# A change to a kernel

A Trainium2 kernel in raw Bass. Each change is traced through the code before it is run; then its result is given, and at the end why.

## The inputs

The reference program's inputs, by name, type and shape:

~~~text
L0_attn_x: float32 [4, 512, 256]
L0_attn_W_q: float32 [256, 256]
L0_attn_W_kv: float32 [256, 256]
L0_attn_W_o: float32 [256, 256]
L0_ffn_router_w: float32 [8, 256]
L0_ffn_w1: float32 [8, 256, 64]
L0_ffn_w2: float32 [8, 64, 256]
L0_ffn_w3: float32 [8, 256, 64]
L1_attn_Wq: float32 [256, 256]
L1_attn_bq: float32 [256]
L1_attn_Wk: float32 [256, 256]
L1_attn_bk: float32 [256]
L1_attn_Wv: float32 [256, 256]
L1_attn_bv: float32 [256]
L1_attn_Wg: float32 [256, 256]
L1_attn_bg: float32 [256]
L1_ffn_gate_w: float32 [256, 8]
L1_ffn_w1: float32 [8, 256, 1024]
L1_ffn_b1: float32 [8, 1024]
L1_ffn_w2: float32 [8, 1024, 256]
L1_ffn_b2: float32 [8, 256]
L1_ffn_wd: float32 [8, 256, 32]
L1_ffn_wu: float32 [8, 32, 256]
L1_ffn_sw1: float32 [256, 1024]
L1_ffn_sb1: float32 [1024]
L1_ffn_sw2: float32 [1024, 256]
L1_ffn_sb2: float32 [256]
L1_ffn_swd: float32 [256, 32]
L1_ffn_swu: float32 [32, 256]
~~~

## The kernel

This version passes the check below. Parts that the changes do not touch are left out, as marked.

~~~python
from contextlib import ExitStack
import numpy as np
import concourse.bass as bass
from concourse import mybir
ALU = mybir.AluOpType
ACT = mybir.ActivationFunctionType
AX = mybir.AxisListType
F32, F16, BF16, U32 = mybir.dt.float32, mybir.dt.float16, mybir.dt.bfloat16, mybir.dt.uint32
P = 128
NSEQ, SEQ, D = 4, 512, 256
T = NSEQ * SEQ
NT = T // P
TPS = SEQ // P
HT = NT // 2
KC = D // P
# ... lines 16 to 18 left out
C0 = E * FF0 // P
HID = 1024
HC = HID // P
RANK = 32
# ... lines 23 to 25 left out
WS = 64.0
LORA = 3 * RANK
# ... lines 28 to 30 left out
CHUNKS = NSEQ * C0
# ... lines 32 to 35 left out
U0, M0 = EARLY * UNITS, EARLY * TPS
U1, M1 = U0 + 2 * E * UNITS, M0 + E * ST
FINAL = ((0, 4), (4, 8), (8, 12), (12, 14), (14, 15), (15, 16))
# ... lines 39 to 47 left out
    def next(self):
        self.done += 1
        return self.trip * self.per + (self.base + self.done)
def build(nc, a, out):
    ctx = ExitStack()
    with ctx:
# ... lines 54 to 62 left out
        sqs, kvn, aq = ([big[0][:, (2 * m + c) * SEQ:(2 * m + c + 1) * SEQ] for c in range(n)]
                        for m, n in ((0, 4), (2, 2), (3, 2)))
        prods = [[big[1][:, (4 * q + m) * SEQ:(4 * q + m + 1) * SEQ] for m in range(4)] for q in range(2)]
        ffn = toks[2]
# ... lines 67 to 76 left out
        ffn0b = hlf[:, 4096:5120].bitcast(BF16).rearrange("p (c d) -> p c d", c=C0)
        hg = [hh[:, 0:C0, 0:SEQ], hlf[:, 0:C0 * SEQ].rearrange("p (c n) -> p c n", c=C0)]
        g3T = hh[:, C0:HC, :].rearrange("p c n -> p (c n)")[0:3 * E, 0:T].bitcast(BF16)
# ... lines 80 to 85 left out
        w2n = big[1][:, 0:1024].rearrange("p (c d) -> p c d", c=C0)
        eb16 = early[:, 0:2048].bitcast(BF16).rearrange("p (w c n) -> p w c n", w=2, c=C0)
# ... lines 88 to 108 left out
        wdf = big[2][:, 3456:4032].rearrange("p (k e r) -> p k e r", k=KC, e=E + 1)
        self32 = big[1][0:3 * E, 2560:3072].rearrange("p (c n) -> p c n", c=C0)
        wus = sb("wus", [LROWS, E + 1, D], F16)
        wdh = sb("wdh", [P, E + 1, KC, LORA], F16)
        wdl = sb("wdl", [P, E + 1, KC, LORA], F16)
# ... lines 114 to 128 left out
        sel = sb("sel", [3 * E, C0, P], BF16)
# ... lines 130 to 156 left out
        bank = [ctx.enter_context(nc.psum_tensor(f"bank{k}", [P, 512], F32)) for k in range(8)]
        xs_dram = nc.dram_tensor("xs_rows", (DUMP, 2 * D), F16, kind="Internal").ap()
        acc_dram = nc.dram_tensor("acc_rows", (ROWS, D), F32, kind="Internal").ap()
        def sem(name):
            return ctx.enter_context(nc.semaphore(name))
# ... lines 162 to 167 left out
        s_small_in = sem("small_in")
# ... lines 169 to 174 left out
        s_prep = sem("prep")
# ... lines 176 to 179 left out
        s_added = sem("added")
# ... lines 181 to 199 left out
        s_gate_diff = sem("gate_diff")
        s_gate_exp = sem("gate_exp")
        s_gate_parts = sem("gate_parts")
        s_gT_ready = sem("gT_ready")
        s_gT_set = sem("gT_set")
        s_proj_ready = sem("proj_ready")
        s_squares = sem("squares")
        s_summed = sem("summed")
        s_norms_ready = sem("norms_ready")
        s_log_made = sem("log_made")
# ... lines 210 to 216 stand in the diff
        s_up_ready = sem("up_ready")
        s_gate_up = sem("gate_up")
        s_silu_ready = sem("silu_ready")
        s_h_made = sem("h_made")
        s_hg_ready = sem("hg_ready")
        s_y0_ready = sem("y0_ready")
        s_y0_set = sem("y0_set")
        s_rows_hi = sem("rows_hi")
        s_rows_lo = sem("rows_lo")
        s_rows_stored = sem("rows_stored")
# ... lines 227 to 244 left out
        s_dve_link = sem("dve_link")
        s_pool_link = sem("pool_link")
# ... lines 247 to 284 left out
        def _(sp):
# ... lines 286 to 299 left out
            for b in range(NSEQ):
                sp.dma_start(x[:, b * TPS:(b + 1) * TPS, :],
# ... lines 302 to 308 left out
            for q in range(2):
                sp.dma_start(wuf[LORA + q:LORA + q + 1, :, :], a["b2"]).then_inc(s_small_in, 16)
            for q in range(3):
                sp.dma_start(wuf[q * RANK:(q + 1) * RANK, :, :],
                             a["wu"].rearrange("e r d -> r e d")).then_inc(s_small_in, 16)
            for k in range(KC):
                sp.dma_start(wdf[:, k, :, :], a["wd"][:, bass.ts(k,
                                                                 P), :].rearrange("e p r -> p e r")).then_inc(s_small_in, 16)
            sp.dma_start(w2n, kp(a["w2_0"])).then_inc(s_ffn0_in, 16)
            sp.dma_start(natural, kp(a["w13_0"])).then_inc(s_ffn0_in, 16)
            late = slice(1 + EARLY * SEQ, DUMP)
# ... lines 320 to 330 left out
            with sp.Fori(0, NSEQ) as b:
                sp.wait_ge(s_rows_lo, b + 1)
                sp.dma_start(xs_dram[bass.ds(b * SEQ + 1, SEQ), :].rearrange("(j p) d -> p j d", p=P),
                             xsp[:, bass.ts(b, TPS), :, :].rearrange("p j h d -> p j (h d)")).then_inc(s_rows_stored, 16)
# ... lines 335 to 343 left out
            def store_shared(b):
                sp.wait_ge(s_y_set, (b + 1) * TPS + free["y_set"])
                sp.dma_start(acc_rows(b * TPS, (b + 1) * TPS),
                             ffn[:, b * TPS:(b + 1) * TPS, :]).then_inc(s_shared_stored, 16)
# ... lines 348 to 362 left out
            for b in (NSEQ - 1, *range(NSEQ - 1)):
                sp.dma_start(ffn[:, b * TPS:(b + 1) * TPS, :],
                             acc_rows(b * TPS, (b + 1) * TPS)).then_inc(s_fin_in[b], 16)
# ... lines 366 to 371 left out
        def _(pool):
# ... lines 373 to 381 left out
            g.tensor_scalar(rwf[:, :, :, :], rwf[:, :, :, :], WS, None, ALU.mult).then_inc(s_pool_link, 1)
            pool.wait_ge(s_pool_link, link.next())
            g.tensor_copy(rwh, rwf[:, :, :, :]).then_inc(s_pool_link, 1)
            pool.wait_ge(s_pool_link, link.next())
            g.tensor_tensor(rwl, rwf[:, :, :, :], rwh,
                            ALU.subtract).then_inc(s_router_split, 1)
            pool.wait_ge(s_bias_in, 16)
            g.tensor_scalar(ab[:, 0:KC], ab[:, 0:KC], 1.0 / (WS * WS), None, ALU.mult)
            g.tensor_scalar(ab[:, KC:3 * KC], ab[:, KC:3 * KC], WS, None, ALU.mult).then_inc(s_bias_set, 1)
            pool.wait_ge(s_ident_in, 32)
            pool.wait_ge(s_consts_in, 7 * 16)
            g.tensor_copy(ident16[:, :], ident[:, :])
            g.tensor_copy(sel[:, :, :], self32)
# ... lines 395 to 427 stand in the diff
                pool.wait_ge(s_xn_ready, b * TPS + (NT + TPS))
                apart(pool)
                g.tensor_copy(xsp[:, seq, 0, :], xn[:, seq, :]).then_inc(s_rows_hi, 1)
                pool.wait_ge(s_rows_hi, b + 1)
                apart(pool)
                g.tensor_tensor(xsp[:, seq, 1, :], xn[:, seq, :], xsp[:, seq, 0, :],
                                ALU.subtract).then_inc(s_rows_lo, 1)
            pool.wait_ge(s_pos_copied, 1)
            g.memset(base[:, 0, :], 0.0).then_inc(s_pool_link, 1)
            pool.wait_ge(s_pool_link, link.next())
            for t in range(1, NT):
                g.tensor_tensor(base[:, t, :], base[:, t - 1, :], tot[:, t - 1, :], ALU.add).then_inc(s_pool_link, 1)
                pool.wait_ge(s_pool_link, link.next())
            posf = pos.rearrange("p t k e -> p t (k e)")
            ohf = oh[:, :, :, :].rearrange("p t k e -> p t (k e)")
            g.tensor_tensor(posf, posf, base, ALU.add).then_inc(s_pool_link, 1)
            pool.wait_ge(s_pool_link, link.next())
            g.tensor_tensor(posf, posf, ohf, ALU.mult).then_inc(s_pool_link, 1)
            pool.wait_ge(s_pool_link, link.next())
            half = E // 2
            while half > 1:
                g.tensor_tensor(pos[:, :, :, 0:half], pos[:, :, :, 0:half], pos[:, :, :, half:2 * half],
                                ALU.add).then_inc(s_pool_link, 1)
                pool.wait_ge(s_pool_link, link.next())
                half //= 2
            g.tensor_tensor(pk, pos[:, :, :, 0], pos[:, :, :, 1], ALU.add).then_inc(s_pool_link, 1)
            pool.wait_ge(s_pool_link, link.next())
            g.tensor_scalar(pk, pk, 1.0, None, ALU.subtract).then_inc(s_pk_ready, 1)
# ... lines 456 to 461 left out
            def scatter(e, q):
# ... lines 463 to 465 left out
                for c in range(ST):
                    pool.wait_ge(s_y_set, e * ST + (M0 + c + 1) + free["y_set"])
                    g.indirect_dma_start(acc_dram[:, :],
                                         bass.IndirectOffsetOnAxis(ap=row[:, c, e:e + 1], axis=0),
                                         ysb[q][:, c, :], None, compute_op=ALU.add).then_inc(s_y_added[q], 16)
# ... lines 471 to 481 left out
        def _(pe):
# ... lines 483 to 489 left out
            def transpose_xn(layer, h, between=None):
                for t in range(h * HT, (h + 1) * HT):
                    pe.wait_ge(s_xn_ready, t + layer * NT + 1)
                    pe.wait_ge(s_xT_lo, t + layer * NT + 1 - TPS + free["xT_lo"])
                    for k in range(KC):
                        last = nc.tensor.transpose(bank[t % TPS][:, k * P:(k + 1) * P], xn[:, t, k * P:(k + 1) * P],
                                                   ident[:, :])
                    last.then_inc(s_xT_ready, 1)
                    if between:
                        between(t - h * HT)
            def router(layer, k0):
                for t in range(NT):
                    dst = bank[k0][:, t * 2 * E:(t + 1) * 2 * E]
                    for k in range(KC):
                        mm(dst, tok(t, k, xTh), rwp[:, layer, k, :], start=(k == 0), stop=False)
                        last = mm(dst[:, 0:E], tok(t, k, xTl), rwh[:, layer, k, :], start=False, stop=(k == KC - 1))
# ... lines 506 to 508 left out
            def fold(g):
# ... lines 510 to 516 left out
                elif g < 3 * KC:
# ... lines 518 to 539 left out
            def norms(b, w):
                pe.wait_ge(s_summed, b * 2 + w + 1)
                mm(bank[4 + w][:, :], heads[:, :], sqs[2 * w], start=True, stop=True).then_inc(s_norms_ready, 1)
            def attend(b, h):
                pe.wait_ge(s_z_made, b + 1)
                if b > 0:
                    pe.wait_ge(s_s_set, (b - 1) * 2 + h + 1)
                for j in (2 * h, 2 * h + 1):
                    dst = bank[6 + h][:, (j % 2) * D:(j % 2 + 1) * D]
                    for m in range(3):
                        if m == 2:
                            pe.wait_ge(s_cross_ready, b + 1)
                        last = mm(dst, prods[b % 2][m][:, j * P:(j + 1) * P], cw[:, m, :], start=(m == 0), stop=(m == 2))
                last.then_inc(s_s0_ready, 1)
            def turn_gates():
                pe.wait_ge(s_gate_parts, 1)
                for b in range(NSEQ):
                    if b > 1:
                        pe.wait_ge(s_gT_set, b - 1)
                    for j in range(TPS):
                        last = nc.tensor.transpose(bank[6 + b % 2][0:3 * E, j * P:(j + 1) * P],
                                                   g3f[:, b * TPS + j, :, :].rearrange("p c e -> p (c e)"), ident[:, :])
                    last.then_inc(s_gT_ready, 1)
                pe.wait_ge(s_gT_set, NSEQ)
            def up(n):
                b, c = divmod(n, C0)
                cols = slice(b * SEQ, (b + 1) * SEQ)
# ... lines 567 to 582 left out
            def down(b, h):
                pe.wait_ge(s_hg_ready, (b + 1) * C0)
                if b > 0:
                    pe.wait_ge(s_y0_set, (b - 1) * 2 + h + 1)
                for j in (2 * h, 2 * h + 1):
                    for c in range(C0):
                        last = mm(bank[6 + h][:, (j % 2) * D:(j % 2 + 1) * D],
                                  hg[b % 2][:, c, j * P:(j + 1) * P], ffn0b[:, c, :], start=(c == 0), stop=(c == C0 - 1))
                last.then_inc(s_y0_ready, 1)
            pe.wait_ge(s_consts_in, 7 * 16)
            spectra(0)
            pe.wait_ge(s_lg_set, 1)
            norms(0, 0)
# ... lines 596 to 606 stand in the diff
            up(0)
            up(1)
            attend(NSEQ - 1, 0)
            attend(NSEQ - 1, 1)
            pe.wait_ge(s_s_set, 2 * NSEQ)
            for n in range(2, CHUNKS):
                up(n)
                if n > C0 and n % C0 in (1, 2):
                    down(n // C0 - 1, n % C0 - 1)
            for h in range(2):
# ... lines 617 to 622 left out
            pe.wait_ge(s_y0_set, 2 * NSEQ)
            def project1(b, c):
                n = b * KC + c
                for w, slot, used in ((0, c, s_k_copied), (1, 2 + c, s_kvprod), (3, 4, s_sig_ready), (2, 5, s_qg_made)):
                    pe.wait_ge(used, n + (1 if w < 2 else 2))
                    cs = slice(w * D + c * P, w * D + (c + 1) * P)
# ... lines 629 to 632 left out
            def turn_s(b, c):
# ... lines 634 to 638 left out
                for j in range(TPS):
# ... lines 640 to 668 left out
            def first_layer(n0, rhs_h, rhs_l, cols, e, w1, between=None):
                for u in range(UNITS):
                    pe.wait_ge(s_hi_ready, n0 + (u - 2) + free["hi_ready"])
                    for k in range(KC):
                        if u < HC:
                            wh, wl, m = w1[:, 0, k, u * P:(u + 1) * P], w1[:, 1, k, u * P:(u + 1) * P], P
                        else:
                            wh = wdh[:, bass.ds(e, 1), k, :].rearrange("p o r -> p (o r)")
                            wl = wdl[:, bass.ds(e, 1), k, :].rearrange("p o r -> p (o r)")
# ... lines 678 to 680 left out
                    if between:
                        between(u)
            def second_layer(m0, tiles, w2, e, units, parity):
                for c in range(tiles):
                    pe.wait_ge(s_y_set, m0 + (c - 1) + free["y_set"])
                    dst = bank[5 + parity(c)][:, 0:D]
                    ns = slice(c * P, (c + 1) * P)
# ... lines 688 to 692 left out
                    ins = mm(dst, a3[:, ns], wus[:, bass.ds(e, 1), :].rearrange("p o d -> p (o d)"),
                             start=False, stop=True)
                    ins.then_inc(s_y_ready, 1)
            def shared(b, n0, m0, w1, w2, between=None):
                first_layer(n0, lambda k: xTh[:, k, bass.ts(b, SEQ)], lambda k: xTl[:, k, bass.ts(b, SEQ)], SEQ, E,
                            w1, between)
                second_layer(m0, TPS, w2, E, lambda c: n0, lambda c: c % 2)
# ... lines 700 to 707 left out
            def expert(e, q, following):
                pe.wait_ge(s_xgT_set, e * ST + ST + free["xgT_set"])
                pe.wait_ge(s_w1_lo, e + 2)
                n0 = e * (2 * UNITS) + U0
                for h in range(2):
                    ns = slice(h * CAP, (h + 1) * CAP)
                    turn = (lambda u: turn_gathered(e + 1, 1 - q, u) if u < ST else None) if following and h == 1 else None
                    first_layer(n0 + h * UNITS, lambda k: xgT[q][:, 0, k, ns], lambda k: xgT[q][:, 1, k, ns], CAP,
                                e, w1p[q], turn)
                pe.wait_ge(s_w2_lo, e + 2)
                second_layer(e * ST + M0, ST, w2p[q], e, lambda c: n0 + (0 if (c + 1) * P <= CAP else UNITS),
# ... lines 719 to 725 stand in the diff
            pe.wait_ge(s_kvprod, NSEQ * KC + free["kvprod"])
            pe.wait_ge(s_sig_ready, NSEQ * KC + free["sig_ready"])
            pe.wait_ge(s_qg_made, NSEQ * KC + free["qg_made"])
            shared(0, 0, 0, w1p[1], w2p[1], lambda u: turn_s(NSEQ - 1, 1) if u == 2 else None)
            pe.wait_ge(s_te_ready, 1)
            pe.wait_ge(s_onehots, 1)
            spans = ((0, ((0, 0, P, 0),)), (1, ((0, P, 2 * P, 0),)),
                     (2, ((0, 2 * P, CAP, 0), (1, 0, P - CAP % P, CAP % P))),
                     (3, ((1, P - CAP % P, 2 * P - CAP % P, 0),)), (4, ((1, 2 * P - CAP % P, CAP, 0),)))
            for c, parts in spans:
# ... lines 736 to 741 left out
            for b in range(1, EARLY):
                shared(b, b * UNITS, b * TPS, w1p[1], w2p[1])
# ... lines 744 to 753 left out
            for n in range(NSEQ - EARLY):
                shared(n + EARLY, n * UNITS + U1, n * TPS + M1, w1p[0], w2p[0])
        @block.scalar
        def _(act):
            link = Links()
            fn = nc.scalar.activation
            def copy(dst, src, **kw):
                return fn(dst, src, ACT.Copy, **kw)
# ... lines 762 to 767 left out
            def deviations(layer, h):
                half = slice(h * HT, (h + 1) * HT)
                act.wait_ge(s_var_ready, 2 * layer + h + 1)
                fn(sd[:, half], var[:, half], ACT.Sqrt).then_inc(s_sd_ready, 1)
            def high(layer, t):
                act.wait_ge(s_xT_ready, layer * NT + t + 1)
                src = bank[t % TPS][:, 0:D].rearrange("p (k n) -> p k n", k=KC)
                if layer == 0:
                    copy(xTb[:, :, t * P:(t + 1) * P], src)
                copy(xTh[:, :, t * P:(t + 1) * P], src).then_inc(s_xT_hi, 1)
            def fold_high():
                act.wait_ge(s_fold_ready, 1)
                for k in range(KC):
                    copy(wp0[:, 0, k, :], bank[5 + k][:, :]).then_inc(s_fold_hi, 1)
                act.wait_ge(s_fold_ready, 2)
                copy(cw[:, 0, :], bank[7][:, 0:D])
                copy(cwi, bank[7][:, D:2 * D]).then_inc(s_cw_set, 1)
# ... lines 785 to 789 left out
            def norm_factors(b, w):
# ... lines 791 to 793 left out
                fn(rn[w], rn[w], ACT.Exp, scale=-0.5).then_inc(s_rn_ready, 1)
            def attention_out(b, h):
                act.wait_ge(s_s0_ready, b * 2 + h + 1)
                copy(s[:, b * TPS + 2 * h:b * TPS + 2 * h + 2, :],
                     bank[6 + h][:, :].rearrange("p (t d) -> p t d", t=2)).then_inc(s_s_set, 1)
            tables("natural_log_exp_and_others")
            for b in range(NSEQ):
                for c in range(2 * KC):
                    act.wait_ge(s_proj_ready, b * 2 * KC + c + 1)
                    fn(sqs[c], bank[c][:, :], ACT.Square).then_inc(s_squares, 1)
# ... lines 804 to 817 stand in the diff
                    fn(wut, wuf, ACT.Identity, scale=masks[0:LROWS, 0:1]).then_inc(s_wu_hi, 1)
# ... lines 819 to 824 stand in the diff
            def ffn_out(b, h):
                act.wait_ge(s_y0_ready, b * 2 + h + 1)
                fn(ffn[:, b * TPS + 2 * h:b * TPS + 2 * h + 2, :],
                   bank[6 + h][:, :].rearrange("p (t d) -> p t d", t=2), ACT.Silu).then_inc(s_y0_set, 1)
            tables("silu_and_others")
            gate_in(0)
            gate_in(1)
# ... lines 832 to 838 stand in the diff
                    ffn_out(n // C0 - 1, n % C0 - 2)
            tables("sqrt_and_others")
            deviations(1, 0)
            tables("silu_and_others")
            for h in range(2):
                ffn_out(NSEQ - 1, h)
            def split_high(n, q):
                act.wait_ge(s_stA_in, n * 16 + 32)
                copy(w1p[q][:, 0, :, :].rearrange("p k f -> p (k f)"), stA[:, :], scale=WS).then_inc(s_w1_hi, 1)
                act.wait_ge(s_stB_in, n * 16 + 16)
                copy(w2p[q][:, 0, :, :].rearrange("p k f -> p (k f)"), stB[:, :], scale=WS).then_inc(s_w2_hi, 1)
            for t in range(HT):
                high(1, t)
            def gates(b, c):
# ... lines 853 to 855 left out
                fn(kT[c], bank[c][:, :], ACT.Identity, bias=ab[:, c:c + 1],
                   scale=1.0 / (WS * WS * WS)).then_inc(s_k_copied, 1)
                act.wait_ge(s_kvq_ready, n * 4 + 3)
                act.wait_ge(s_qg_made, n - 1 + free["qg_made"])
                fn(sigT[c], bank[4][:, :], ACT.Sigmoid, bias=ab[:, 3 * KC + c:3 * KC + c + 1],
                   scale=1.0 / WS).then_inc(s_sig_ready, 1)
            def attended(b, c):
                act.wait_ge(s_s_turned, b * KC + (c + 1) + free["s_turned"])
                copy(s[:, bass.ts(b, TPS), c * P:(c + 1) * P],
                     bank[6 + c][:, :].rearrange("p (j d) -> p j d", j=TPS)).then_inc(s_s_copied, 1)
# ... lines 866 to 884 left out
            fn(gateb, lg2, ACT.Exp, scale=1.0 / WS).then_inc(s_prob_exp, 1)
            act.wait_ge(s_counts_ready, 1)
            copy(ybuf[:, 0:4 * E * NT], bank[7][:, :]).then_inc(s_pos_copied, 1)
# ... lines 888 to 894 left out
            def gelu_units(n0, col0, cols, e, between=None):
                for u in range(UNITS):
# ... lines 897 to 900 left out
                    if u < HC:
                        bias = b1[:, bass.ds(e, 1), u:u + 1].rearrange("p o c -> p (o c)")
                        fn(hf[u % 3][:, 0:cols], src[:, 0:cols], ACT.Gelu, bias=bias, scale=1.0 / WS)
                        ins = fn(hh[:, u, col0:col0 + cols], src[:, 0:cols], ACT.Gelu, bias=bias, scale=1.0 / WS)
                    else:
                        fn(hf[u % 3][0:LORA, 0:cols], src[0:LORA, 0:cols], ACT.Gelu, scale=1.0 / WS)
                        ins = fn(t16[:, 0:cols], src[0:LORA, 0:cols], ACT.Gelu, scale=1.0 / WS)
                    ins.then_inc(s_hi_ready, 1)
                    if between:
                        between(u)
            tables("gelu_and_others")
            act.wait_ge(s_b1_in, 16)
            for b in range(EARLY):
                act.wait_ge(s_y_ready, b * TPS + free["y_ready"])
# ... lines 915 to 924 left out
            for n in range(NSEQ - EARLY):
                act.wait_ge(s_y_ready, n * TPS + M1 + free["y_ready"])
                gelu_units(n * UNITS + U1, 0, SEQ, E)
            for t0, t1 in FINAL:
                if t0 < M0:
                    act.wait_ge(s_fin_in[t0 // TPS], 16)
                else:
                    act.wait_ge(s_y_set, t1 - M0 + M1 + free["y_set"])
                fn(ffn[:, t0:t1, :], ffn[:, t0:t1, :], ACT.Silu).then_inc(s_silu1, 1)
        @block.vector
        def _(dve):
            link = Links()
            v = nc.vector
# ... lines 938 to 944 stand in the diff
                                     x[:, bass.ds(b * TPS + j, 1), :].rearrange("p o d -> p (o d)"))
                ins.then_inc(s_stats_ready, 1)
            def variances(layer, h):
                half = slice(h * HT, (h + 1) * HT)
                dve.wait_ge(s_stats_ready, layer * NSEQ + (h + 1) * NSEQ // 2)
                for t in range(h * HT, (h + 1) * HT):
                    ins = v.bn_aggr(mv[:, t, :], stt[:, t, :])
                ins.then_inc(s_dve_link, 1)
                dve.wait_ge(s_dve_link, link.next())
                v.tensor_scalar(var[:, half], mv[:, half, 1], EPS, None, ALU.add).then_inc(s_var_ready, 1)
            def scales(layer, h):
                half = slice(h * HT, (h + 1) * HT)
                dve.wait_ge(s_sd_ready, 2 * layer + h + 1)
                v.reciprocal(rstd[:, half], sd[:, half]).then_inc(s_dve_link, 1)
                dve.wait_ge(s_dve_link, link.next())
            def normalise(t):
                v.tensor_scalar(xn[:, t, :], x[:, t, :], mv[:, t, 0:1], rstd[:, t:t + 1],
                                ALU.subtract, ALU.mult).then_inc(s_xn_ready, 1)
            def low(layer, t):
                dve.wait_ge(s_xT_hi, layer * NT + t + 1)
                v.tensor_tensor(xTl[:, :, t * P:(t + 1) * P],
                                bank[t % TPS][:, 0:D].rearrange("p (k n) -> p k n", k=KC),
                                xTh[:, :, t * P:(t + 1) * P], ALU.subtract).then_inc(s_xT_lo, 1)
            def bcast(m, shape):
                return m.unsqueeze(2).to_broadcast(shape)
            def logits(layer, k0):
                dve.wait_ge(s_logits_ready, layer + 1)
                parts = bank[k0][:, 0:NT * 2 * E].rearrange("p (t h e) -> p t h e", t=NT, h=2)
# ... lines 973 to 979 stand in the diff
                rev = rev8[:, :].unsqueeze(1).to_broadcast([P, NT, E])
                for k in range(2):
                    src = lg[:, :, :] if k == 0 else lg2
                    v.reduce_max(mx[:, k, :], src, axis=AX.X).then_inc(s_dve_link, 1)
                    dve.wait_ge(s_dve_link, link.next())
                    v.tensor_tensor(cand, src, bcast(mx[:, k, :], [P, NT, E]), ALU.is_equal).then_inc(s_dve_link, 1)
                    dve.wait_ge(s_dve_link, link.next())
                    v.tensor_tensor(cand, cand, rev, ALU.mult).then_inc(s_dve_link, 1)
                    dve.wait_ge(s_dve_link, link.next())
                    v.reduce_max(rk[:, k, :], cand, axis=AX.X).then_inc(s_dve_link, 1)
                    dve.wait_ge(s_dve_link, link.next())
                    v.tensor_tensor(oh[:, :, k, :], rev, bcast(rk[:, k, :], [P, NT, E]),
                                    ALU.is_equal).then_inc(s_dve_link, 1)
                    dve.wait_ge(s_dve_link, link.next())
# ... lines 994 to 999 stand in the diff
            variances(0, 0)
            scales(0, 0)
            for i in range(HT + 2):
                if i < HT:
                    normalise(i)
                if i in (4, 7):
                    statistics((i - 4) // 3 + 2, 0)
                if i > 1:
                    low(0, i - 2)
            variances(0, 1)
            scales(0, 1)
            for i in range(HT, NT + 2):
                if i < NT:
                    normalise(i)
                if i > HT + 1:
                    low(0, i - 2)
            dve.wait_ge(s_fold_hi, 2)
            for k in range(KC):
                v.tensor_tensor(wp0[:, 1, k, :], bank[5 + k][:, :], wp0[:, 0, k, :],
                                ALU.subtract).then_inc(s_fold_lo, 1)
            def summed(b, w):
# ... lines 1021 to 1026 stand in the diff
                ins.then_inc(s_spectra, 1)
            def cumulated(b):
                dve.wait_ge(s_spectra, b * 2 + 1)
                for c in range(KC):
# ... lines 1031 to 1046 stand in the diff
                dve.wait_ge(s_dve_link, link.next())
                v.reciprocal(gt[:, 2, :], gt[:, 2, :]).then_inc(s_dve_link, 1)
                dve.wait_ge(s_dve_link, link.next())
                v.tensor_tensor(gt[:, 3, :], gt[:, 3, :], gt[:, 2, :], ALU.mult).then_inc(s_dve_link, 1)
                v.tensor_tensor(gate, oh[:, :, 0, :], bcast(gt[:, 2, :], [P, NT, E]), ALU.mult)
                dve.wait_ge(s_dve_link, link.next())
                v.tensor_tensor(gateb, oh[:, :, 1, :], bcast(gt[:, 3, :], [P, NT, E]),
                                ALU.mult).then_inc(s_dve_link, 1)
                dve.wait_ge(s_dve_link, link.next())
                v.tensor_tensor(gate, gate, gateb, ALU.add).then_inc(s_dve_link, 1)
                dve.wait_ge(s_dve_link, link.next())
                for c in range(3):
                    v.tensor_copy(g3[:, :, c, :], gate).then_inc(s_dve_link, 1)
                    dve.wait_ge(s_dve_link, link.next())
                    ins = v.tensor_copy(g3f[:, :, c, :], g3[:, :, c, :])
                    if c < 2:
                        ins.then_inc(s_dve_link, 1)
                        dve.wait_ge(s_dve_link, link.next())
                        v.tensor_tensor(gate, gate, g3f[:, :, c, :], ALU.subtract).then_inc(s_dve_link, 1)
# ... lines 1066 to 1097 stand in the diff
                v.tensor_tensor(h0[:, n % C0, :], silub[:, n % C0, :], bank[2 + n % 2][:, :],
                                ALU.mult).then_inc(s_h_made, 1)
            def gated(n):
                b, c = divmod(n, C0)
                if b > 1:
                    dve.wait_ge(s_y0_ready, (b - 1) * 2)
                dve.wait_ge(s_gate_up, n + 1)
                dve.wait_ge(s_h_made, n + 1)
                v.tensor_tensor(hg[b % 2][:, c, :], h0[:, c, :], bank[4 + n % 2][:, :],
                                ALU.mult).then_inc(s_hg_ready, 1)
            for n in range(CHUNKS + 1):
                if n < CHUNKS:
# ... lines 1110 to 1118 stand in the diff
                if i < HT:
                    normalise(i)
                if i > 1:
                    low(1, i - 2)
            def attention(b, c):
                n = b * KC + c
                dve.wait_ge(s_kvq_ready, n * 4 + 2)
                dve.wait_ge(s_k_copied, n + 1 + free["k_copied"])
                v.scalar_tensor_tensor(kvT[c], bank[2 + c][:, :], ab[:, KC + c:KC + c + 1], kT[c],
                                       ALU.add, ALU.mult).then_inc(s_kvprod, 1)
                dve.wait_ge(s_kvprod, n + 1 + free["kvprod"])
                v.tensor_tensor_scan(kvT[c], ones[:, 0:1].to_broadcast([P, SEQ]), kvT[c], 0.0,
                                     ALU.mult, ALU.add).then_inc(s_dve_link, 1)
                dve.wait_ge(s_kvq_ready, n * 4 + 4)
                dve.wait_ge(s_sig_ready, n + 1 + free["sig_ready"])
                dve.wait_ge(s_s_turned, n - 1 + free["s_turned"])
                v.scalar_tensor_tensor(sT[c], bank[5][:, :], ab[:, 2 * KC + c:2 * KC + c + 1], sigT[c],
                                       ALU.add, ALU.mult).then_inc(s_qg_made, 1)
# ... lines 1137 to 1150 stand in the diff
            scales(1, 1)
            for t in range(HT, HT + TPS):
                normalise(t)
            attention(0, 1)
            for t in range(HT + TPS, NT):
                normalise(t)
            attention(1, 0)
            attention(1, 1)
            for t in range(HT, NT):
                low(1, t)
            logits(1, 4)
            top2(1)
            ohf = oh[:, :, :, :].rearrange("p t k e -> p t (k e)")
            v.tensor_tensor(lg2, lg[:, :, :], bcast(mx[:, 0, :], [P, NT, E]), ALU.subtract).then_inc(s_prob_sub, 1)
            def choices():
# ... lines 1166 to 1168 left out
                v.tensor_reduce(gt[:, 0, :], gateb, AX.X, ALU.add).then_inc(s_dve_link, 1)
# ... lines 1170 to 1174 left out
                v.tensor_reduce(gt[:, 1, :], cand, AX.X, ALU.add).then_inc(s_dve_link, 1)
# ... lines 1176 to 1178 left out
                v.tensor_scalar(pws.rearrange("p t k -> p k t"), pw[:, :, :], WS, None,
# ... lines 1180 to 1183 left out
                v.tensor_tensor(pwl, pws, pwh, ALU.subtract).then_inc(s_dve_link, 1)
                dve.wait_ge(s_dve_link, link.next())
                for n, part in ((1, pwh), (2, pwl)):
                    ins = v.tensor_tensor(te[:, :, :, n * E:(n + 1) * E], oh[:, :, :, :],
                                          part.unsqueeze(3).to_broadcast([P, NT, 2, E]), ALU.mult)
                ins.then_inc(s_te_ready, 1)
            def low1(n, q):
                dve.wait_ge(s_w1_hi, n + 1)
                v.scalar_tensor_tensor(w1p[q][:, 1, :, :].rearrange("p k f -> p (k f)"), stA[:, :], WS,
                                       w1p[q][:, 0, :, :].rearrange("p k f -> p (k f)"),
                                       ALU.mult, ALU.subtract).then_inc(s_w1_lo, 1)
            def low2(n, q):
                dve.wait_ge(s_w2_hi, n + 1)
                v.scalar_tensor_tensor(w2p[q][:, 1, :, :].rearrange("p k f -> p (k f)"), stB[:, :], WS,
                                       w2p[q][:, 0, :, :].rearrange("p k f -> p (k f)"),
                                       ALU.mult, ALU.subtract).then_inc(s_w2_lo, 1)
# ... lines 1200 to 1208 left out
            def split_units(n0, col0, cols, between=None):
                for u in range(UNITS):
                    dve.wait_ge(s_hi_ready, n0 + (u + 1) + free["hi_ready"])
                    if u < HC:
                        ins = v.tensor_tensor(hl[:, u, col0:col0 + cols], hf[u % 3][:, 0:cols],
                                              hh[:, u, col0:col0 + cols], ALU.subtract)
                    else:
# ... lines 1216 to 1218 left out
                        ins = v.tensor_tensor(a3[0:LORA, col0:col0 + cols], hf[u % 3][0:LORA, 0:cols], tm[:, 0:cols],
                                              ALU.subtract)
                    ins.then_inc(s_hf_split, 1)
                    if between:
                        between(u)
# ... lines 1224 to 1227 left out
            def shared_out(b, c, added):
                t = b * TPS + c
                dve.wait_ge(s_y_ready, (t if not added else t - M0 + M1) + 1 + free["y_ready"])
                if added:
                    ins = v.scalar_tensor_tensor(ffn[:, t, :], bank[5 + c % 2][:, 0:D], 0.2 / WS, ffn[:, t, :],
                                                 ALU.mult, ALU.add)
                else:
                    ins = v.tensor_scalar(ffn[:, t, :], bank[5 + c % 2][:, 0:D], 0.2 / WS, None, ALU.mult)
                ins.then_inc(s_y_set, 1)
                return ins
            def slots(u):
                if u < HC:
                    for t in (2 * u, 2 * u + 1):
                        for k in range(2):
                            ins = v.tensor_scalar(onehot[:, t, k, :], iota[:, :], pk[:, t, k:k + 1], None, ALU.is_equal)
                    if u == HC - 1:
                        ins.then_inc(s_onehots, 1)
# ... lines 1245 to 1247 left out
            for c in range(TPS):
# ... lines 1249 to 1254 left out
            v.tensor_scalar(ws[:, :, :], found[:, :, 2 * E:3 * E], 1.0 / (WS * WS), None,
                            ALU.mult).then_inc(s_dve_link, 1)
            dve.wait_ge(s_dve_link, link.next())
            v.tensor_tensor(row[:, :, :], found[:, :, 0:E], rowf[:, :, :], ALU.add)
            v.scalar_tensor_tensor(ws[:, :, :], found[:, :, E:2 * E], 1.0 / (WS * WS), ws[:, :, :],
                                   ALU.mult, ALU.add).then_inc(s_idx_set, 1)
# ... lines 1261 to 1268 left out
            for b in range(2, EARLY):
                split_units(b * UNITS, 0, SEQ)
                for c in range(TPS):
# ... lines 1272 to 1274 left out
            def expert(e, q, following):
                for h in range(2):
                    turn = (lambda u: turned(e + 1, 1 - q, u) if u < ST else None) if following and h == 1 else None
# ... lines 1278 to 1293 left out
            def final(n):
                seq = slice(*FINAL[n])
                dve.wait_ge(s_silu1, n + 1)
                v.tensor_tensor(ffn[:, seq, :], ffn[:, seq, :], s[:, seq, :], ALU.mult).then_inc(s_dve_link, 1)
                dve.wait_ge(s_dve_link, link.next())
                v.tensor_tensor(x[:, seq, :], x[:, seq, :], ffn[:, seq, :], ALU.add).then_inc(s_out_ready, 1)
            split_units(U1, 0, SEQ)
            dve.wait_ge(s_fin_in[NSEQ - 1], 16)
            for c in range(TPS):
                shared_out(3, c, True)
                if c < TPS - 1:
# ... lines 1305 to 1307 left out
def constants():
# ... lines 1309 to 1327 left out
    masks[RANK:2 * RANK, 0] = WS
    masks[LORA + 1, 0] = WS
    masks[2 * RANK:LORA, 2] = 1.0
    masks[:NH, 1] = 1.0
    masks[NH:, 3] = -1.0
    sel = np.zeros((3 * E, C0, P), np.float32)
    for r in range(3 * E):
        for c in range(C0):
# ... lines 1336 to 1377 left out
~~~

## The check

Each version is built for the chip and then run in the instruction-level simulator with its race detector on. The run must end, and the outputs must be finite and agree with the reference within bounds. A version can fail by a data race, a semaphore race, a deadlock, NaN or inf, wrong values, a read of memory that it has not written, or a refusal by the build. The simulator fills memory that was never written with NaN and refuses most reads of bytes that still belong to an earlier tile.

## Change 1, to the kernel above

~~~diff
--- before.py
+++ after.py
@@ -210,7 +210,9 @@
         s_rn_ready = sem("rn_ready")
         s_spectra = sem("spectra")
         s_z_made = sem("z_made")
-        s_cross_made = sem("cross_made")
+        s_wd_hi = sem("wd_hi")
+        s_wd_lo = sem("wd_lo")
+        s_wd_set = sem("wd_set")
         s_cross_ready = sem("cross_ready")
         s_s0_ready = sem("s0_ready")
         s_s_set = sem("s_set")
@@ -395,33 +397,6 @@
             pool.wait_ge(s_ffn0_in, 32)
             g.tensor_copy(ffn0b, w2n).then_inc(s_prep, 1)
             g.tensor_copy(ffn0, natural).then_inc(s_prep, 1)
-            def crossed(b):
-                pool.wait_ge(s_cross_made, b + 1)
-                u, w = prods[b % 2][2:4]
-                g.tensor_tensor(u, u, w, ALU.add).then_inc(s_cross_ready, 1)
-            crossed(0)
-            pool.wait_ge(s_small_in, 16 * 7)
-            g.tensor_scalar(wdf, wdf, WS, None, ALU.mult).then_inc(s_pool_link, 1)
-            pool.wait_ge(s_pool_link, link.next())
-            for k in range(KC):
-                for r in range(3):
-                    ins = g.tensor_copy(wdh[:, :, k, r * RANK:(r + 1) * RANK], wdf[:, k, :, :])
-            ins.then_inc(s_pool_link, 1)
-            crossed(1)
-            pool.wait_ge(s_pool_link, link.next())
-            for k in range(KC):
-                for r in range(3):
-                    rs = slice(r * RANK, (r + 1) * RANK)
-                    ins = g.tensor_tensor(wdl[:, :, k, rs], wdf[:, k, :, :], wdh[:, :, k, rs], ALU.subtract)
-            ins.then_inc(s_prep, 1)
-            crossed(2)
-            crossed(3)
-            for b in range(NSEQ - 1):
-                seq = slice(b * TPS, (b + 1) * TPS)
-                pool.wait_ge(s_y0_set, 2 * (b + 1))
-                g.tensor_tensor(ffn[:, seq, :], ffn[:, seq, :], s[:, seq, :], ALU.mult).then_inc(s_pool_link, 1)
-                pool.wait_ge(s_pool_link, link.next())
-                g.tensor_tensor(x[:, seq, :], x[:, seq, :], ffn[:, seq, :], ALU.add).then_inc(s_added, 1)
             pool.wait_ge(s_hg_ready, CHUNKS)
             with pool.Fori(0, NSEQ) as b:
                 seq = bass.ts(b, TPS)
@@ -596,11 +571,12 @@
             norms(0, 1)
             for b in range(1, NSEQ):
                 spectra(b)
-                if b == 1:
+                if b == 2:
+                    pe.wait_ge(s_s_set, 2)
                     turn_gates()
                 norms(b, 0)
+                norms(b, 1)
                 attend(b - 1, 0)
-                norms(b, 1)
                 attend(b - 1, 1)
             pe.wait_ge(s_prep, 2)
             pe.wait_ge(s_spectra, 2 * NSEQ)
@@ -719,7 +695,7 @@
                              lambda c: (q * ST + c) % 2)
             pe.wait_ge(s_w1_lo, 1)
             pe.wait_ge(s_w2_lo, 1)
-            pe.wait_ge(s_prep, 3)
+            pe.wait_ge(s_wd_set, 1)
             pe.wait_ge(s_wu_set, 1)
             pe.wait_ge(s_pos_copied, 1)
             pe.wait_ge(s_k_copied, NSEQ * KC + free["k_copied"])
@@ -804,14 +780,15 @@
                 if b == 0:
                     act.wait_ge(s_gate_diff, 1)
                     fn(gt[:, 3, :], gt[:, 0, :], ACT.Exp, scale=1.0 / WS).then_inc(s_gate_exp, 1)
-                if b == 1:
+                if b == 2:
                     for i in range(NSEQ):
                         act.wait_ge(s_gT_ready, i + 1)
                         copy(g3T[:, i * SEQ:(i + 1) * SEQ], bank[6 + i % 2][0:3 * E, :]).then_inc(s_gT_set, 1)
                 for w in range(2):
                     norm_factors(b, w)
-                    if b > 0:
-                        attention_out(b - 1, w)
+                if b > 0:
+                    for h in range(2):
+                        attention_out(b - 1, h)
                 if b == 0:
                     act.wait_ge(s_small_in, 16 * 7)
                     act.wait_ge(s_ident_in, 32)
@@ -819,6 +796,16 @@
                 if b == 1:
                     act.wait_ge(s_stA_in, 16)
                     copy(wa1[:, 0, :, :].rearrange("p k f -> p (k f)"), stA[:, :], scale=WS).then_inc(s_wa_hi, 1)
+                    for k in range(KC):
+                        for r in range(3):
+                            ins = copy(wdh[:, :, k, r * RANK:(r + 1) * RANK], wdf[:, k, :, :], scale=WS)
+                    ins.then_inc(s_wd_hi, 1)
+                if b == 3:
+                    act.wait_ge(s_wd_lo, 1)
+                    for k in range(KC):
+                        for r in range(1, 3):
+                            ins = copy(wdl[:, :, k, r * RANK:(r + 1) * RANK], wdl[:, :, k, 0:RANK])
+                    ins.then_inc(s_wd_set, 1)
             def gate_in(n):
                 act.wait_ge(s_up_ready, 2 * n + 1)
                 fn(silub[:, n % C0, :], bank[n % 2][:, :], ACT.Silu).then_inc(s_silu_ready, 1)
@@ -832,7 +819,6 @@
             for h in range(2):
                 attention_out(NSEQ - 1, h)
             act.wait_ge(s_wu_set, 1)
-            act.wait_ge(s_prep, 3)
             for n in range(2, CHUNKS):
                 gate_in(n)
                 if n > C0 and n % C0 in (2, 3):
@@ -938,7 +924,7 @@
             def statistics(b, layer):
                 if layer == 0:
                     dve.wait_ge(s_x_in[b], 16)
-                elif b < NSEQ - 1:
+                else:
                     dve.wait_ge(s_added, b + 1)
                 for j in range(TPS):
                     ins = v.bn_stats(stt[:, bass.ds(b * TPS + j, 1), :].rearrange("p o c -> p (o c)"),
@@ -973,7 +959,7 @@
                 v.tensor_copy(lg[:, :, :], parts[:, :, 0, :]).then_inc(s_dve_link, 1)
                 dve.wait_ge(s_dve_link, link.next())
                 v.tensor_tensor(lg[:, :, :], lg[:, :, :], parts[:, :, 1, :], ALU.add).then_inc(s_lg_set, 1)
-            def top2(layer):
+            def top2(layer, between=None):
                 dve.wait_ge(s_lg_set, layer + 1)
                 if layer == 0:
                     dve.wait_ge(s_consts_in, 7 * 16)
@@ -994,6 +980,8 @@
                     if k == 0:
                         v.scalar_tensor_tensor(lg2, oh[:, :, 0, :], -3.0e38, lg[:, :, :], ALU.mult,
                                                ALU.add).then_inc(s_dve_link, 1)
+                        if between:
+                            between()
                         dve.wait_ge(s_dve_link, link.next())
             statistics(0, 0)
             statistics(1, 0)
@@ -1021,6 +1009,8 @@
                 dve.wait_ge(s_squares, b * 2 * KC + 2 * w + 2)
                 v.tensor_tensor(sqs[2 * w], sqs[2 * w], sqs[2 * w + 1], ALU.add).then_inc(s_summed, 1)
             def scaled(b, w):
+                if b > 0:
+                    dve.wait_ge(s_z_made, b)
                 dve.wait_ge(s_rn_ready, b * 2 + w + 1)
                 for c in range(KC):
                     ins = v.tensor_tensor((kvn, aq)[w][c], bank[2 * w + c][:, :], rn[w], ALU.mult)
@@ -1031,16 +1021,21 @@
                     ins = v.tensor_tensor_scan(kvn[c], ones[:, 0:1].to_broadcast([P, SEQ]), kvn[c], 0.0,
                                                ALU.mult, ALU.add)
                 ins.then_inc(s_dve_link, 1)
-            def products(b):
+                return link.next()
+            def products(b, scanned, following):
                 if b > 1:
                     dve.wait_ge(s_s0_ready, (b - 2) * 2 + 2)
                 dve.wait_ge(s_spectra, b * 2 + 2)
-                dve.wait_ge(s_dve_link, link.next())
+                dve.wait_ge(s_dve_link, scanned)
                 u = prods[b % 2]
                 v.tensor_tensor(u[2], aq[0], kvn[1], ALU.mult)
-                v.tensor_tensor(u[3], aq[1], kvn[0], ALU.mult).then_inc(s_cross_made, 1)
+                v.tensor_tensor(u[3], aq[1], kvn[0], ALU.mult).then_inc(s_dve_link, 1)
                 v.tensor_tensor(u[0], aq[0], kvn[0], ALU.mult)
+                if following:
+                    summed(b + 1, 1)
                 v.tensor_tensor(u[1], aq[1], kvn[1], ALU.mult).then_inc(s_z_made, 1)
+                dve.wait_ge(s_dve_link, link.next())
+                v.tensor_tensor(u[2], u[2], u[3], ALU.add).then_inc(s_cross_ready, 1)
             def gates():
                 dve.wait_ge(s_gate_exp, 1)
                 v.tensor_scalar(gt[:, 2, :], gt[:, 3, :], 1.0, None, ALU.add).then_inc(s_dve_link, 1)
@@ -1066,32 +1061,45 @@
                         dve.wait_ge(s_dve_link, link.next())
                 ins.then_inc(s_gate_parts, 1)
             logits(0, 4)
-            top2(0)
+            top2(0, lambda: summed(0, 0))
             v.tensor_tensor(gt[:, 0, :], mx[:, 1, :], mx[:, 0, :], ALU.subtract).then_inc(s_gate_diff, 1)
+            summed(0, 1)
             dve.wait_ge(s_cw_set, 1)
             v.tensor_scalar(cw[:, 1, :], cw[:, 0, :], masks[:, 3:4], None, ALU.mult).then_inc(s_dve_link, 1)
             v.tensor_scalar(cw[:, 2, :], cwi, masks[:, 3:4], -1.0, ALU.mult, ALU.mult)
             dve.wait_ge(s_dve_link, link.next())
             v.scalar_tensor_tensor(cw[:, 1, :], cwi, masks[:, 1:2], cw[:, 1, :], ALU.mult, ALU.add)
             for b in range(NSEQ):
-                summed(b, 0)
-                summed(b, 1)
+                scaled(b, 0)
+                scaled(b, 1)
+                scanned = cumulated(b)
+                if b < NSEQ - 1:
+                    summed(b + 1, 0)
+                if b == 0:
+                    dve.wait_ge(s_prep, 1)
+                products(b, scanned, b < NSEQ - 1)
                 if b == 0:
                     gates()
-                scaled(b, 0)
-                cumulated(b)
-                scaled(b, 1)
-                if b == 0:
-                    dve.wait_ge(s_prep, 1)
-                products(b)
-                if b == 0:
+                if b == 1:
                     dve.wait_ge(s_wu_hi, 1)
                     v.scalar_tensor_tensor(wus[:, :, :], wuf, WS, wut, ALU.mult, ALU.subtract).then_inc(s_wu_set, 1)
-                if b == 1:
+                    dve.wait_ge(s_wd_hi, 1)
+                    for k in range(KC):
+                        ins = v.scalar_tensor_tensor(wdl[:, :, k, 0:RANK], wdf[:, k, :, :], WS, wdh[:, :, k, 0:RANK],
+                                                     ALU.mult, ALU.subtract)
+                    ins.then_inc(s_wd_lo, 1)
+                if b == 2:
                     dve.wait_ge(s_wa_hi, 1)
                     v.scalar_tensor_tensor(wa1[:, 1, :, :].rearrange("p k f -> p (k f)"), stA[:, :], WS,
                                            wa1[:, 0, :, :].rearrange("p k f -> p (k f)"),
                                            ALU.mult, ALU.subtract).then_inc(s_wa_split, 1)
+            def weighted(b, first):
+                seq = slice(b * TPS, (b + 1) * TPS)
+                if first:
+                    dve.wait_ge(s_y0_set, 2 * (b + 1))
+                    v.tensor_tensor(ffn[:, seq, :], ffn[:, seq, :], s[:, seq, :], ALU.mult).then_inc(s_dve_link, 1)
+                else:
+                    v.tensor_tensor(x[:, seq, :], x[:, seq, :], ffn[:, seq, :], ALU.add).then_inc(s_added, 1)
             def inner(n):
                 dve.wait_ge(s_silu_ready, n + 1)
                 dve.wait_ge(s_up_ready, 2 * n + 2)
@@ -1110,9 +1118,13 @@
                     inner(n)
                 if n > 0:
                     gated(n - 1)
-                if n == 3 * C0 - 1:
-                    statistics(0, 1)
-            statistics(1, 1)
+                if n % C0 == 1 and n > 2 * C0:
+                    weighted(n // C0 - 2, True)
+                if n % C0 == 2 and n > 2 * C0:
+                    dve.wait_ge(s_dve_link, link.next())
+                    weighted(n // C0 - 2, False)
+                if n % C0 == 3 and n > 2 * C0:
+                    statistics(n // C0 - 2, 1)
             variances(1, 0)
             scales(1, 0)
             for i in range(HT + 2):
@@ -1137,14 +1149,12 @@
                 dve.wait_ge(s_dve_link, link.next())
                 dve.wait_ge(s_qg_made, n + 1 + free["qg_made"])
                 v.tensor_tensor(sT[c], sT[c], kvT[c], ALU.mult).then_inc(s_sT_made, 1)
-            seq = slice((NSEQ - 1) * TPS, NT)
-            dve.wait_ge(s_y0_set, 2 * NSEQ)
-            v.tensor_tensor(ffn[:, seq, :], ffn[:, seq, :], s[:, seq, :], ALU.mult).then_inc(s_dve_link, 1)
-            statistics(2, 1)
-            dve.wait_ge(s_dve_link, link.next())
-            v.tensor_tensor(x[:, seq, :], x[:, seq, :], ffn[:, seq, :], ALU.add).then_inc(s_dve_link, 1)
-            dve.wait_ge(s_dve_link, link.next())
-            statistics(3, 1)
+            for b in (2, 3):
+                weighted(b, True)
+                dve.wait_ge(s_dve_link, link.next())
+                weighted(b, False)
+            for b in (2, 3):
+                statistics(b, 1)
             variances(1, 1)
             dve.wait_ge(s_bias_set, 1)
             attention(0, 0)
~~~

### Trace

1. Hunks in order.
 - Semaphores: `cross_made` goes; `wd_hi`, `wd_lo`, `wd_set` arrive.
 - Pool: `crossed`, the `wdf` scaling, `wdh`/`wdl`, the third `s_prep` increment, and the multiply/add on `ffn` and `x` go.
 - PE: `turn_gates` moves to b == 2 behind `s_s_set` 2 (banks 6, 7); both `norms` (banks 4, 5) precede both `attend`; `s_prep` 3 becomes `s_wd_set` 1.
 - ACT: the gT copies move to b == 2, `attention_out` follows both `norm_factors`, `wdh` is made at b == 1, the repeats of `wdl` at b == 3; the `s_prep` 3 wait goes.
 - DVE: `top2` takes a callback; `scaled`, `cumulated`, `products` and `summed` are reordered; `gates`, `wus` and `wa1` come later; `weighted` is new.

2. Values of the LoRA weights. Before, Pool scaled `wdf` by 64 in place. Now `copy(wdh..., wdf..., scale=WS)` and `wdf * WS - wdh` give the same split, since 64 is a power of two. DVE writes columns 0:32 for both k; ACT copies them to 32:64 and 64:96. Each slice is [P, 9, 32] on both sides. The operands are all in SBUF and legal for ACT and DVE.

3. Is `wdf` loaded and still intact? ACT waits `s_small_in` 16*7 at b == 0; the DMAs are 2 + 3 + 2 = 7. DVE reads it after `s_wd_hi`, which inherits that wait. `wdf` is big[2] 3456:4032, inside `ffn` tiles 13 to 15, overwritten by `ffn_out(3, h)`. ACT has met `act.wait_ge(s_wd_lo, 1)` by then, so the removed `s_prep` 3 is replaced. PE reads `wdh`/`wdl` behind `s_wd_set`, last in the chain wd_hi, wd_lo, wd_set. Every byte has a writer first.

4. Remaining `s_prep`: Pool makes 2 increments. The printed waits are DVE 1 and PE 2, both reachable. A wait in unprinted lines cannot be checked.

5. Start on DVE. In `top2(0)`, k = 0 increments the link, runs `summed(0,0)` (needs `s_squares` 2), then waits for the link; `summed` adds no link increment, so the count holds. ACT makes four squares before waiting `s_gate_diff`, and PE runs `spectra(0)` before waiting `s_lg_set`. No cycle there. `norms(0,1)` writes bank 5 after `s_summed` 2, which DVE issues after its fold reads.

6. DVE b = 0: `scaled` twice, giving `s_spectra` 2; `cumulated` waits 1, scans and returns its link value; `summed(1,0)` needs squares 6; `products` waits 2 and `scanned`. u[3] increments the link, `summed(1,1)` needs squares 8, then u[1] gives `z_made` 1. Could squares 8 need `z_made` 1? PE issues `spectra(1)` before any attend, and ACT's b = 0 tail waits only on DMAs in the printed lines. The waits inside `spectra` are not shown. The add waits for the link of u[3], with u[2] completed before it, and raises `cross_ready` 1.

7. b = 1: `scaled` waits `z_made` 1, so the reads of `kvn`/`aq` are finished. `rn_ready` 3 and 4 come from `norms(1,*)`, fed by sums 3 and 4, already made. `summed(2,*)` needs squares 12: PE reaches `spectra(2)` after `attend(0,*)`, which needs z and cross 1, both made. ACT reaches its b = 2 squares after `attention_out(0,*)` and the `wdh` copies, none waiting for DVE b = 1. DVE then meets `wu_hi` and `wd_hi`.

8. b = 2: PE waits `s_s_set` 2 (ACT at b = 1), then transposes into banks 6 and 7 behind `s_gate_parts`. ACT copies four times; the final `s_gT_set` 4 frees both banks before `attend(1,*)`. `rn_ready` 5, 6 follow. `products(2)` waits `s0_ready` 2, so prods[0] is free; `summed(3,1)` needs squares 16, from `spectra(3)` after `attend(1,*)`, which needs `z_made` 2 and `cross_ready` 2. b = 3: no following sum, `s0_ready` 4 is reached, ACT's `s_wd_lo` is met. The loop ends.

9. Overwrites. `sqs` of b+1 is written by ACT after both `norm_factors(b)`, hence after the PE reads. ACT rewrites `rn[0]` only after a sum that DVE issued behind `s_spectra` 2b+1, and `rn[1]` after one behind 2b+2. u[2] is rewritten in place only by DVE, and PE waits `cross_ready` for m == 2.

10. Does later work lean on Pool's removed waits? Pool lost `y0_set` 2, 4, 6 before writing `xsp`. It keeps `s_hg_ready` 16 and `s_xn_ready` 20, the latter implying DVE passed `y0_set` 4. Whether `xsp` shares bytes with something `down(2)` reads is in unprinted lines; the old code left `down(3)` uncovered likewise.

11. `weighted` in the chunk loop, with C0 = 4 (`ffn0b` holds 1024 bf16 per partition as C0 × 256). n = 9: `y0_set` 2, made by ACT after its chunk 7. n = 10: link wait, add, `s_added` 1. n = 11: `statistics(0,1)`. n = 13, 14, 15 do b = 1 with `y0_set` 4 from ACT chunk 11. n = 16 does nothing. No other link increment falls between a multiply and its wait. `variances(1,0)` needs `stats_ready` 6 = 4 + 2.

12. Tail: b = 2 waits `y0_set` 6, b = 3 waits 8. ACT raises these after `deviations(1,0)`, whose variance DVE already issued. `s_added` reaches 3 and 4, matching `else: dve.wait_ge(s_added, b + 1)`. `s` is read after `y0_set`, behind `attention_out` on in-order ACT.

13. Longer lives. `g3f` must survive until PE's b == 2, and `gates` now writes its scratch after `products(0)`. `wut` is now read after `products(1)`. If `g3f` or `wut` lay in prods[1] the values would break. Their placements are unprinted; a `wut` of 2304 fp16 elements and a `wuf` of 2304 fp32 would exactly fill big[2] below 3456, which suggests they are outside `prods`.

14. Weighing: no fault is found in the printed lines. The riskiest new access is DVE's in-place add on u[2], closed by the link wait before it and by `s_cross_ready` on PE. The next is `turn_gates` over banks 6 and 7, closed by `pe.wait_ge(s_s_set, 2)`. What is left is unseen aliasing. The forecast is a pass.

Verdict before the run: it passes the check (chance of passing: 79 in 100).

### Result

The version passed the check.

## Why change 1 passed

A near version failed with a semaphore race:

~~~text
SemaphoreRace: Activation (I-4065) increments semaphore 116:prep from 2 to 3 and is not ordered after PE (I-973)'s wait for it >= 2, which can be met by Pool (I-229) (incremented it to 2) and also by this update: on hardware the wait may pass after either.
~~~

From that version to this one:

~~~diff
--- before.py
+++ after.py
@@ -213,4 +213,5 @@
         s_wd_hi = sem("wd_hi")
         s_wd_lo = sem("wd_lo")
+        s_wd_set = sem("wd_set")
         s_cross_ready = sem("cross_ready")
         s_s0_ready = sem("s0_ready")
@@ -695,5 +696,5 @@
             pe.wait_ge(s_w1_lo, 1)
             pe.wait_ge(s_w2_lo, 1)
-            pe.wait_ge(s_prep, 3)
+            pe.wait_ge(s_wd_set, 1)
             pe.wait_ge(s_wu_set, 1)
             pe.wait_ge(s_pos_copied, 1)
@@ -805,5 +806,5 @@
                         for r in range(1, 3):
                             ins = copy(wdl[:, :, k, r * RANK:(r + 1) * RANK], wdl[:, :, k, 0:RANK])
-                    ins.then_inc(s_prep, 1)
+                    ins.then_inc(s_wd_set, 1)
             def gate_in(n):
                 act.wait_ge(s_up_ready, 2 * n + 1)
@@ -819,5 +820,4 @@
                 attention_out(NSEQ - 1, h)
             act.wait_ge(s_wu_set, 1)
-            act.wait_ge(s_prep, 3)
             for n in range(2, CHUNKS):
                 gate_in(n)
~~~

The third stage of preparation moved from Pool to Activation, and `s_prep` is where that move could most easily break.

Pool still raises `s_prep` twice, for `ffn0b` and then `ffn0`, and PE waits `pe.wait_ge(s_prep, 2)` before its gate and up work. In the kernel before the change the third increment also came from Pool, behind the other two on the same in-order queue, so a count of 2 always included both copies.

In the near version Activation made the third increment. It follows `s_wd_lo`. DVE raises that only after its own `dve.wait_ge(s_prep, 1)`, so Pool's first increment is covered, but no printed line orders it after Pool's second. One from Pool plus one from Activation could meet PE's wait while the `ffn0` copy was unfinished. The message names this pair: Activation's update from 2 to 3 against PE's wait for at least 2. The rule, that a wait must not be reachable through an increment that it did not count and that is ordered neither after it nor after the increments it counted, fits the message.

Here `ins.then_inc(s_wd_set, 1)` and `pe.wait_ge(s_wd_set, 1)` use their own semaphore, leaving only Pool's increments printed on `s_prep`. Activation's `s_prep` 3 wait could go because by then Activation has met `act.wait_ge(s_wd_lo, 1)`, which DVE raises after its reads of `wdf`.

On a chip. No chip run of this version is shown, and a pass in the simulator leaves that open.

The trace in hindsight. The forecast was right. Step 4 decided it by counting two Pool increments and waits of 1 and 2, but it tested only whether the waits are reachable, not whether another engine could satisfy them. Step 14 ranks other accesses as riskiest.

Step 12 is false: "ACT raises these after `deviations(1,0)`". `y0_set` 6 comes from `ffn_out(2, 1)` at n = 15, inside the chunk loop and before `deviations(1, 0)`; only 7 and 8 come after it. Its conclusion stands.

Steps 4, 6, 10 and 13 rested partly on left-out lines, and step 13's layout is a guess. The pass settles, for the simulator, the doubts over `xsp`, `g3f` and `wut` aliasing and the unseen waits in `spectra`.

To carry over. When one stage of a shared counting semaphore moves to another engine, check for each existing wait whether the new increment can take the place of an earlier one, and give that stage its own semaphore if nothing orders it after those waits or after the increments they counted.
